# A change to a kernel

A Trainium2 kernel in raw Bass. Each change is traced through the code before it is run; then its result is given, and at the end why.

## The inputs

From the reference program:

~~~python
kernel_name = 'mk_adj_ffn_d1_adj_r2_9a0968'
~~~

The reference program's inputs, by name, type and shape:

~~~text
x: float32 [512, 128]
adj: int32 [512, 512]
L0_gnn_h_neigh: float32 [512, 128]
L0_gnn_Wq: float32 [128, 128]
L0_gnn_bq: float32 [128]
L0_gnn_Wk: float32 [128, 128]
L0_gnn_bk: float32 [128]
L0_gnn_Wv: float32 [128, 128]
L0_gnn_bv: float32 [128]
L0_gnn_Wo: float32 [128, 128]
L0_gnn_bo: float32 [128]
L0_gnn_E: float32 [2, 128]
L0_ffn_w1s: float32 [255, 128]
L0_ffn_b1s: float32 [255]
L0_ffn_w2s: float32 [255, 128, 128]
L0_ffn_b2s: float32 [255, 128]
~~~

## The kernel

This version passes the check below. Parts that the changes do not touch are left out, as marked.

~~~python
from contextlib import ExitStack
import concourse.bass as bass
from concourse import mybir
F32 = mybir.dt.float32
I32 = mybir.dt.int32
F16 = mybir.dt.float16
BF16 = mybir.dt.bfloat16
AX_X = mybir.AxisListType.X
ALU = mybir.AluOpType
ACT = mybir.ActivationFunctionType
P = 128
N_TOK = 512
N_NEIGH = 512
D = 128
HEADS = 8
DH = D // HEADS
TILES = N_TOK // P
NT = N_NEIGH // P
UNITS = TILES * HEADS
DEPTH = 7
LEVELS = DEPTH + 1
NODES = 2 ** LEVELS - 1
NODES_PAD = 2 ** LEVELS
LEAVES = 2 ** DEPTH
LEAF0 = LEAVES - 1
EPS = 1e-5
MASKED = 1e9
SCALE = float(DH) ** -0.5
RING = 4
W2_PARTS = 4
HALF = 4
STEP = 2 * HALF
BY_DVE = (2, 3)
BY_ACT = STEP - sum(BY_DVE)
SUMS = STEP
SUMMED_AFTER = ((), (0, 1), (2,), (3,))
STORED_AFTER = ((), (), (0, 1), (2, 3))
LAG = 2
PARTS = 3
PAIRS = ((0, 0), (0, 1), (0, 2), (1, 0), (1, 1), (2, 0))
STACK = len(PAIRS) * DH
K_RUNS = ((0, 3, 0, 1), (3, 2, 0, 1), (5, 1, 0, 1))
Q_RUNS = ((0, 1, 0, 3), (3, 1, 1, 2), (5, 1, 2, 1))
Q_SLICES = ((0, P), (P, N_TOK))
TILE_SLICES = tuple((lo // P, hi // P) for lo, hi in Q_SLICES)
GROUPS = ((0, 2), (2, 4))
BIASES = 2 * D + NODES
BV, BO, B1 = 0, D, 2 * D
def list_entries(nc, engine, nodes, at):
    at = nc.s_assert_within(at, 0, TILES * NODES_PAD - STEP,
                            skip_runtime_bounds_check_because="at is a multiple of STEP inside the lists")
    _, found = nc.values_load_multi_w_load_instructions(
        nodes[0:1, bass.ds(at, STEP)], engines=(engine,), min_val=0, max_val=NODES,
        skip_runtime_bounds_check_because="entries are node numbers, NODES past the list's end")
    return found
def list_lengths(nc, engine, entries):
    _, lengths = nc.values_load_multi_w_load_instructions(
        entries[0:1, 0:TILES], engines=(engine,), min_val=STEP, max_val=NODES_PAD)
    return lengths
# ... lines 60 to 67 left out
def gnn_ffn_kernel(nc, x, adj, neigh_t, w_t, cols, rows, w1_t, w2_t, b2, k_parts, q_parts, x1_rows, out):
    with ExitStack() as ctx:
        def sb(name, shape, dt=F32):
            return ctx.enter_context(nc.sbuf_tensor(name, shape, dt))
        def ps(name):
            return ctx.enter_context(nc.psum_tensor(name, [P, 512], F32))
        def sem(name):
            return ctx.enter_context(nc.semaphore(name))
        def view(tensor, lo, size, dt, pattern, **dims):
            return tensor.rearrange("p a n -> p (a n)").bitcast(dt)[:, lo:lo + size].rearrange(pattern, **dims)
        w2 = sb("w2", [P, NODES_PAD, D])
        x_sb = sb("x_sb", [P, TILES, D])
        mask = sb("mask", [P, TILES, N_NEIGH], BF16)
        msg = sb("msg", [P, N_NEIGH])
        w_sb = sb("w_sb", [P, 4, D])
        col_sb = sb("col_sb", [P, 4])
        row_sb = sb("row_sb", [P, BIASES])
# ... lines 85 to 88 left out
        before = sb("before", [P, P], F16)
# ... lines 90 to 100 left out
        h_sb, o_sb = (row_pair[:, i, :].rearrange("p (t d) -> p t d", d=D) for i in range(2))
        h_t = sb("h_t", [P, N_TOK])
        early = sb("early", [P, 2 * HEADS + PARTS, N_NEIGH], BF16)
        k_st = early[:, 0:HEADS, :]
        q_st = early[:, HEADS:2 * HEADS, :]
        k_p = early[:, 2 * HEADS:, :]
        q_p = sb("q_p", [P, PARTS, N_TOK], BF16)
        v_st = sb("v_st", [P, NT, HEADS, PARTS, DH], BF16)
        prob = sb("prob", [P, RING, N_NEIGH])
# ... lines 110 to 113 left out
        o_t = sb("o_t", [P, N_TOK])
        x1 = sb("x1", [P, TILES, D])
        sides = sb("sides", [P, TILES, LEAVES, 2], F16)
# ... lines 117 to 133 left out
        adj_sb = prob[:].bitcast(I32)
        k_f, q_f, v_f = o_t[:], x1[:].rearrange("p t d -> p (t d)"), o_sb[:].rearrange("p t d -> p (t d)")
# ... lines 136 to 141 left out
        h_p = view(q_p[:], 0, TILES * 2 * D, F16, "p (t i d) -> p t i d", i=2, d=D)
# ... lines 143 to 146 left out
        s_ps = ctx.enter_context(nc.psum_tensor("s_ps", [P, 4, 512], F32))
        score_ps = [s_ps[:, i, :] for i in range(2)]
        o_ps = [s_ps[:, 2 + i, 0:HEADS * PARTS * DH] for i in range(2)]
        turn_ps = [ps(f"turn_ps{i}") for i in range(2)]
        aux_ps = ps("aux_ps")
        misc_ps = ps("misc_ps")
        product_ps = [[s_ps[:, j, 0:D] for j in range(HALF)],
                      [b[:, 0:D] for b in (turn_ps[0], turn_ps[1], aux_ps, misc_ps)]]
        x_in, adj_in, w_in, neigh_in = sem("x_in"), sem("adj_in"), sem("w_in"), sem("neigh_in")
        col_in, row_in, b2_zero, b2_in, w1_in = (
            sem("col_in"), sem("row_in"), sem("b2_zero"), sem("b2_in"), sem("w1_in"))
        w2_in = [sem(f"w2_in{i}") for i in range(W2_PARTS)]
        consts, consts2, msg_ready, mask_ready = sem("consts"), sem("consts2"), sem("msg_ready"), sem("mask_ready")
        veps_ready, rstd_ready, h_ready, ht_ready = (
            sem("veps_ready"), sem("rstd_ready"), sem("h_ready"), sem("ht_ready"))
        x_biased, k_split, v_split = sem("x_biased"), sem("k_split"), sem("v_split")
        q_split, q_done, q_out, q_stacked = (
            [sem(f"{what}{i}") for i in range(len(Q_SLICES))] for what in ("q_split", "q_done", "q_out", "q_stacked"))
        k_done, h_turned, v_done = sem("k_done"), sem("h_turned"), sem("v_done")
        k_out, k_stacked = sem("k_out"), sem("k_stacked")
        scored, masked, exped, turned, hi_moved, lo_moved, summed = (
            sem("scored"), sem("masked"), sem("exped"), sem("turned"), sem("hi_moved"), sem("lo_moved"),
            sem("summed"))
# ... lines 170 to 193 left out
        def stack(eng, dst, src, runs, stacked, lo=0, hi=512):
            parts = src.rearrange("i (c h) n -> (i c) h n", h=HEADS)
            for r, n, i, times in runs:
                rows = parts[i * DH:(i + n) * DH, :, lo:hi]
                if times > 1:
                    rows = rows.unsqueeze(0).to_broadcast([times, n * DH, HEADS, hi - lo])
                eng.dma_start(dst[r * DH:(r + n * times) * DH, :, lo:hi], rows).then_inc(stacked, 16)
        def by_act(half):
            first = (HALF - BY_DVE[0]) * half
            return [(first + j - BY_DVE[half], j) for j in range(BY_DVE[half], HALF)]
        @block.sync
        def _(sp):
            sp.dma_start(msg[:], neigh_t).then_inc(neigh_in, 16)
            sp.dma_start(x_sb[:], x.rearrange("(t p) d -> p t d", p=P)).then_inc(x_in, 16)
            sp.dma_start(adj_sb, adj.rearrange("(t p) n -> p t n", p=P)).then_inc(adj_in, 16)
            sp.wait_ge(k_split, 2 * PARTS)
            sp.dma_start(k_parts.rearrange("i p n -> p i n"), k_p[:]).then_inc(k_out, 16)
            for i, (lo, hi) in enumerate(Q_SLICES):
                sp.wait_ge(q_split[i], 2 * PARTS)
                sp.dma_start(q_parts.rearrange("i p n -> p i n")[:, :, lo:hi], q_p[:, :, lo:hi]).then_inc(q_out[i], 16)
                if i == 0:
                    sp.wait_ge(k_out, 16)
                    stack(sp, k_st, k_parts, K_RUNS, k_stacked)
                sp.wait_ge(q_out[i], 16)
                stack(sp, q_st, q_parts, Q_RUNS, q_stacked[i], lo, hi)
            sp.wait_ge(k_stacked, 16 * len(K_RUNS))
            sp.wait_ge(b2_zero, 1)
            sp.dma_start(b2_sb[:, 0, :], b2[0:P, :]).then_inc(b2_in, 16)
            sp.dma_start(b2_sb[0:NODES - P, 1, :], b2[P:NODES, :]).then_inc(b2_in, 16)
            per = NODES_PAD // W2_PARTS
            for i in range(W2_PARTS):
                n0, n1 = i * per, min((i + 1) * per, NODES)
                sp.dma_start(w2[:, n0:n1, :], w2_t[:, n0 * D:n1 * D].rearrange("p (n o) -> p n o", o=D)
                             ).then_inc(w2_in[i], 16)
        @block.gpsimd
        def _(pool):
            nc.gpsimd.memset(ident[:], 0.0).then_inc(consts, 1)
            nc.gpsimd.memset(mhalf[:], -0.5).then_inc(consts, 1)
            pool.wait_ge(consts, 1)
            nc.gpsimd.affine_select(out=ident[:], in_=ident[:], compare_op=ALU.not_equal, fill=1.0,
                                    base=0, pattern=[[-1, P]], channel_multiplier=1).then_inc(consts, 1)
            nc.gpsimd.memset(b2_sb[:], 0.0).then_inc(b2_zero, 1)
            nc.gpsimd.memset(zero_col[:], 0.0).then_inc(zero_ready, 1)
            pool.wait_ge(consts, 3)
            for i, (t0, t1) in enumerate(TILE_SLICES):
                pool.wait_ge(veps_ready, i + 1)
                nc.gpsimd.tensor_tensor(rstd[:, t0:t1], veps[:, t0:t1], mhalf[:, t0:t1], ALU.pow
                                        ).then_inc(rstd_ready, 1)
            pool.wait_ge(row_in, 16)
            pool.wait_ge(h_ready, 2)
            nc.gpsimd.tensor_tensor(x_sb[:], x_sb[:], row_sb[:, BO:BO + D].unsqueeze(1).to_broadcast([P, TILES, D]),
                                    ALU.add).then_inc(x_biased, 1)
            for i in range(PARTS - 1):
                pool.wait_ge(v_split, 2 * i + 2)
                nc.gpsimd.tensor_tensor(v_f.rearrange("p (a c) -> p a c", c=DH),
                                        v_f.rearrange("p (a c) -> p a c", c=DH),
                                        v_st[:, :, :, i, :].rearrange("p m h c -> p (m h) c"),
                                        ALU.subtract).then_inc(v_split, 1)
            nc.gpsimd.memset(ones_h[:], 1.0).then_inc(consts2, 1)
            nc.gpsimd.memset(w2[:, NODES:NODES_PAD, :], 0.0).then_inc(consts2, 1)
            nc.gpsimd.memset(path[:], 0.0).then_inc(consts2, 1)
            nc.gpsimd.memset(before[:], 1.0).then_inc(consts2, 1)
            pool.wait_ge(consts2, 4)
            nc.gpsimd.memset(path[:, :, 0:1], 1.0).then_inc(consts2, 1)
            nc.gpsimd.affine_select(out=before[:], in_=before[:], compare_op=ALU.is_gt, fill=0.0,
# ... lines 259 to 295 left out
            tile_turns(nc, pool, list_lengths(nc, pool.engine, entries), nodes, add_scaled, store)
            pool.wait_ge(stored, 16 * TILES)
        @block.scalar
        def _(act):
            act.dma_start(col_sb[:], cols).then_inc(col_in, 16)
            act.dma_start(w_sb[:], w_t.rearrange("p (m o) -> p m o", m=4)).then_inc(w_in, 16)
            act.preload_act_table(ACT.Exp)
            act.dma_start(row_sb[:], rows.to_broadcast([P, BIASES])).then_inc(row_in, 16)
            act.dma_start(w1_sb[:], w1_t).then_inc(w1_in, 16)
            act.wait_ge(k_done, 1)
            nc.scalar.activation(k_f, aux_ps[:], ACT.Identity, bias=col_sb[:, 1:2]).then_inc(k_split, 1)
            for i in range(PARTS):
                act.wait_ge(k_split, 2 * i + 1)
                nc.scalar.activation(k_p[:, i, :], k_f, ACT.Copy).then_inc(k_split, 1)
            for i in range(PARTS):
                act.wait_ge(v_split, 2 * i + 1)
                nc.scalar.activation(v_st[:, :, :, i, :].rearrange("p m h c -> p (m h) c"),
                                     v_f.rearrange("p (a c) -> p a c", c=DH), ACT.Copy).then_inc(v_split, 1)
            for u in range(UNITS + LAG):
                if u >= LAG:
# ... lines 316 to 320 left out
                if u < UNITS:
                    t, h = divmod(u, HEADS)
                    act.wait_ge(masked, u + 1)
                    nc.scalar.activation(prob[:, u % RING, :], prob[:, u % RING, :], ACT.Exp,
                                         bias=negmax[:, t, h:h + 1], scale=-1.0,
                                         accum_out=psums[:, t, h:h + 1]).then_inc(exped, 1)
            act.preload_act_table(ACT.Gelu)
# ... lines 328 to 337 left out
            act.wait_ge(zero_ready, 1)
            act.wait_ge(summed, UNITS)
            act.wait_ge(lo_moved, UNITS)
            for i in range(len(Q_SLICES)):
                act.wait_ge(q_stacked[i], 16 * len(Q_RUNS))
            act.wait_ge(k_out, 16)
# ... lines 344 to 382 left out
        def _(pe):
            def keep_busy(n):
                for _ in range(n):
                    nc.tensor.matmul(s_ps[:, 3, :], ones_h[:], count_row[:], start=True, stop=True)
            def transposes(bank, src, done, t0=0, t1=TILES):
                for t in range(t0, t1):
                    last = nc.tensor.transpose(bank[:, t * P:(t + 1) * P], src[:, t, :], ident[:])
                last.then_inc(done, 1)
            pe.wait_ge(consts, 3)
            pe.wait_ge(w_in, 16)
            pe.wait_ge(msg_ready, 1)
            nc.tensor.matmul(aux_ps[:], w_sb[:, 1, :], msg[:], start=True, stop=True).then_inc(k_done, 1)
            for i, ((lo, hi), (t0, t1)) in enumerate(zip(Q_SLICES, TILE_SLICES)):
                pe.wait_ge(h_ready, i + 1)
                transposes(turn_ps[i], h_sb, h_turned, t0, t1)
                if i == 1:
                    for m in range(NT):
                        last = nc.tensor.matmul(turn_ps[0][:, m * D:(m + 1) * D], msg[:, m * P:(m + 1) * P],
                                                w_sb[:, 2, :], start=True, stop=True)
                    last.then_inc(v_done, 1)
                    pe.wait_ge(k_split, 1)
                pe.wait_ge(ht_ready, i + 1)
                nc.tensor.matmul((misc_ps, aux_ps)[i][:, 0:hi - lo], w_sb[:, 0, :], h_t[:, lo:hi],
                                 start=True, stop=True).then_inc(q_done[i], 1)
            def scores(u):
                t, h = divmod(u, HEADS)
                if u >= 2:
                    pe.wait_ge(masked, u - 1)
                if u == HEADS:
                    pe.wait_ge(q_stacked[1], 16 * len(Q_RUNS))
                nc.tensor.matmul(score_ps[u % 2], q_st[0:STACK, h, t * P:(t + 1) * P], k_st[0:STACK, h, :],
                                 start=True, stop=True).then_inc(scored, 1)
            def weighted_values(u):
                t, h = divmod(u, HEADS)
                pe.wait_ge(lo_moved, u + 1)
                if h == 0 and t >= 2:
                    pe.wait_ge(o_moved, t - 1)
                for i in range(2):
                    for m in range(NT):
                        last = nc.tensor.matmul(o_ps[t % 2][:, h * PARTS * DH:(h + 1) * PARTS * DH],
                                                prob_t[:, u % 2, i, m * P:(m + 1) * P],
                                                v_st[:, m, h].rearrange("p i c -> p (i c)"),
                                                start=(i == 0 and m == 0), stop=(i == 1 and m == NT - 1))
                last.then_inc(summed, 1)
            pe.wait_ge(k_stacked, 16 * len(K_RUNS))
            pe.wait_ge(q_stacked[0], 16 * len(Q_RUNS))
            scores(0)
            scores(1)
            for u in range(UNITS):
                if u + 2 < UNITS:
                    scores(u + 2)
# ... lines 434 to 436 left out
                if u == 0:
                    pe.wait_ge(v_split, 1)
                if u == 1:
                    pe.wait_ge(ht_ready, 2)
# ... lines 441 to 444 left out
                if u == LAG:
                    pe.wait_ge(v_split, 2 * PARTS)
                if u >= LAG:
                    weighted_values(u - LAG)
            for u in range(UNITS - LAG, UNITS):
# ... lines 450 to 457 left out
            for i, (t0, t1) in enumerate(GROUPS):
                pe.wait_ge(ot_ready, i + 1)
                for t in range(t0, t1):
                    last = nc.tensor.matmul((misc_ps, aux_ps)[i][:, t * D:(t + 1) * D], o_t[:, t * P:(t + 1) * P],
                                            w_sb[:, 3, :], start=True, stop=True)
# ... lines 463 to 576 left out
        def _(dve):
# ... lines 578 to 590 left out
            def normalise(src, nth, t0=0, t1=TILES):
                dve.wait_ge(rstd_ready, nth)
                for t in range(t0, t1):
                    ins = nc.vector.tensor_scalar(h_sb[:, t, :], src[:, t, :], mv[:, t, 0:1],
                                                  rstd[:, t:t + 1], ALU.subtract, ALU.mult)
                ins.then_inc(h_ready, 1)
            def split(src, parts, done, at=0):
                for i in range(len(parts)):
                    nc.vector.tensor_copy(parts[i], src).then_inc(done, 1)
                    at += 1
                    if i < len(parts) - 1:
                        dve.wait_ge(done, at)
                        nc.vector.tensor_tensor(src, src, parts[i], ALU.subtract).then_inc(done, 1)
                        at += 1
                        dve.wait_ge(done, at)
            for half in range(2):
                dve.sem_inc(added[half], STEP)
            dve.wait_ge(neigh_in, 16)
            dve.wait_ge(col_in, 16)
            nc.vector.tensor_scalar(msg[:], msg[:], col_sb[:, 3:4], None, ALU.add).then_inc(msg_ready, 1)
            dve.wait_ge(x_in, 16)
            for t0, t1 in TILE_SLICES:
                statistics(x_sb, t0, t1)
            def turn_back(i):
                lo, hi = Q_SLICES[i]
                dve.wait_ge(h_turned, i + 1)
                nc.vector.tensor_copy(h_t[:, lo:hi], turn_ps[i][:, lo:hi]).then_inc(ht_ready, 1)
            def key_rest(i):
                dve.wait_ge(k_split, 2 * i + 2)
                nc.vector.tensor_tensor(k_f, k_f, k_p[:, i, :], ALU.subtract).then_inc(k_split, 1)
            def query_parts(i):
                lo, hi = Q_SLICES[i]
                dve.wait_ge(q_done[i], 1)
                nc.vector.tensor_scalar(q_f[:, lo:hi], (misc_ps, aux_ps)[i][:, 0:hi - lo], col_sb[:, 0:1], -SCALE,
                                        ALU.add, ALU.mult).then_inc(q_split[i], 1)
                dve.wait_ge(q_split[i], 1)
                split(q_f[:, lo:hi], [q_p[:, j, lo:hi] for j in range(PARTS)], q_split[i], 1)
            normalise(x_sb, 1, *TILE_SLICES[0])
            key_rest(0)
            turn_back(0)
            normalise(x_sb, 2, *TILE_SLICES[1])
            key_rest(1)
            query_parts(0)
            turn_back(1)
            dve.wait_ge(v_done, 1)
            dve.wait_ge(row_in, 16)
            nc.vector.tensor_tensor(v_f.rearrange("p (m d) -> p m d", d=D),
                                    turn_ps[0][:].rearrange("p (m d) -> p m d", d=D),
                                    row_sb[:, BV:BV + D].unsqueeze(1).to_broadcast([P, NT, D]), ALU.add
                                    ).then_inc(v_split, 1)
            query_parts(1)
            dve.wait_ge(adj_in, 16)
            nc.vector.tensor_scalar(mask[:], adj_sb, 0.0, MASKED, ALU.is_equal, ALU.mult).then_inc(mask_ready, 1)
            dve.wait_ge(mask_ready, 1)
            for u in range(UNITS + LAG):
                if u < UNITS:
                    t, h = divmod(u, HEADS)
                    dve.wait_ge(scored, u + 1)
                    if u >= RING:
                        dve.wait_ge(turned, u - RING + 1)
                    nc.vector.tensor_tensor_reduce(out=prob[:, u % RING, :], in0=score_ps[u % 2],
                                                   in1=mask[:, t, :], scale=1.0, scalar=3.0e38,
                                                   op0=ALU.add, op1=ALU.min,
                                                   accum_out=negmax[:, t, h:h + 1]).then_inc(masked, 1)
                if u >= LAG:
                    v = u - LAG
# ... lines 657 to 789 left out
_INS = ("x", "adj", "neigh_t", "w_t", "cols", "rows", "w1_t", "w2_t", "b2")
def kernel(**inputs):
# ... lines 792 to 795 left out
    by_channel = np.arange(D).reshape(HEADS, DH).T.reshape(-1)
    wq, wk = g["L0_gnn_Wq"][by_channel], g["L0_gnn_Wk"][by_channel]
    bq, bk = g["L0_gnn_bq"][by_channel], g["L0_gnn_bk"][by_channel]
    laid = {
# ... lines 800 to 803 left out
        "cols": np.stack([bq, bk, g["L0_gnn_E"][0], g["L0_gnn_E"][1]], axis=1),
# ... lines 805 to 810 left out
    arrays, args = {}, []
    for name in _INS:
        a = np.ascontiguousarray(laid[name])
        arrays[f"in_{name}"] = a
        args.append(nc.dram_tensor(f"in_{name}", a.shape, mybir.dt.from_np(a.dtype), kind="ExternalInput").ap())
    for name in ("k_parts", "q_parts"):
        args.append(nc.dram_tensor(name, (PARTS, D, 512), BF16, kind="Internal").ap())
    args.append(nc.dram_tensor("x1_rows", (N_TOK, D), F32, kind="Internal").ap())
    args.append(nc.dram_tensor("out_x", (N_TOK, D), F32, kind="ExternalOutput").ap())
# ... lines 820 to 823 left out
~~~

## The check

Each version is built for the chip and then run in the instruction-level simulator with its race detector on. The run must end, and the outputs must be finite and agree with the reference within bounds. A version can fail by a data race, a semaphore race, a deadlock, NaN or inf, wrong values, a read of memory that it has not written, or a refusal by the build. The simulator fills memory that was never written with NaN and refuses most reads of bytes that still belong to an earlier tile. The race detector takes semaphore waits and drains, with what follows from them, as order. Queue order serves between TensorE's matmuls and transposes, except in the row-tile case below; on another engine it does not order a compute instruction's write after an earlier compute instruction's read, whatever the distance. It also counts as data races, when nothing orders them, two engines on one PSUM bank and 32-partition quadrant, reads included; two matmuls from different row tiles of one tiling mode into one bank and quadrant; and two Pool instructions in which different Q7 cores both read or both write the same 16 partitions, the cores being counted from each operand's start partition. A wait on an engine's compute instruction covers its earlier compute instructions. Most reads of SBUF or PSUM bytes last written under another tensor's name are refused, padding included.

## Change 1, to the kernel above

~~~diff
--- before.py
+++ after.py
@@ -36,14 +36,19 @@
 SUMMED_AFTER = ((), (0, 1), (2,), (3,))
 STORED_AFTER = ((), (), (0, 1), (2, 3))
 LAG = 2
+LATE = (2, 6)
+WARM_UP = 12
 PARTS = 3
-PAIRS = ((0, 0), (0, 1), (0, 2), (1, 0), (1, 1), (2, 0))
-STACK = len(PAIRS) * DH
-K_RUNS = ((0, 3, 0, 1), (3, 2, 0, 1), (5, 1, 0, 1))
-Q_RUNS = ((0, 1, 0, 3), (3, 1, 1, 2), (5, 1, 2, 1))
+SIDE = 2
+BANDS = 4
+BAND = P // BANDS
+PRODUCTS = ((0, 0), (0, 1), (1, 2))
+SPLIT_AT = 3 * (NODES_PAD // W2_PARTS)
 Q_SLICES = ((0, P), (P, N_TOK))
 TILE_SLICES = tuple((lo // P, hi // P) for lo, hi in Q_SLICES)
 GROUPS = ((0, 2), (2, 4))
+WQ, WK, WV, WO = 0, SIDE, 2 * SIDE, 2 * SIDE + 1
+BQ, BK, EDGE = 0, SIDE, 2 * SIDE
 BIASES = 2 * D + NODES
 BV, BO, B1 = 0, D, 2 * D
 def list_entries(nc, engine, nodes, at):
@@ -65,7 +70,7 @@
             turn(s, list_entries(nc, eng.engine, nodes, e - start + s * NODES_PAD), e)
         after(s, end)
         start = end
-def gnn_ffn_kernel(nc, x, adj, neigh_t, w_t, cols, rows, w1_t, w2_t, b2, k_parts, q_parts, x1_rows, out):
+def gnn_ffn_kernel(nc, x, adj, neigh_t, w_t, cols, rows, w1_t, w2_t, b2, x1_rows, out):
     with ExitStack() as ctx:
         def sb(name, shape, dt=F32):
             return ctx.enter_context(nc.sbuf_tensor(name, shape, dt))
@@ -79,8 +84,13 @@
         x_sb = sb("x_sb", [P, TILES, D])
         mask = sb("mask", [P, TILES, N_NEIGH], BF16)
         msg = sb("msg", [P, N_NEIGH])
-        w_sb = sb("w_sb", [P, 4, D])
-        col_sb = sb("col_sb", [P, 4])
+        w_sb = sb("w_sb", [P, 2 * SIDE + 2, D])
+        col_sb = sb("col_sb", [P, 2 * SIDE + 2])
+        lane = sb("lane", [P, 1], I32)
+        odd = sb("odd", [P, 1], I32)
+        from_even = sb("from_even", [P, 1])
+        from_odd = sb("from_odd", [P, 1])
+        bq_scaled = sb("bq_scaled", [P, SIDE])
         row_sb = sb("row_sb", [P, BIASES])
         w1_sb = sb("w1_sb", [P, NODES])
         b2_sb = sb("b2_sb", [P, 2, D])
@@ -100,11 +110,7 @@
         row_pair = sb("row_pair", [P, 2, TILES * D])
         h_sb, o_sb = (row_pair[:, i, :].rearrange("p (t d) -> p t d", d=D) for i in range(2))
         h_t = sb("h_t", [P, N_TOK])
-        early = sb("early", [P, 2 * HEADS + PARTS, N_NEIGH], BF16)
-        k_st = early[:, 0:HEADS, :]
-        q_st = early[:, HEADS:2 * HEADS, :]
-        k_p = early[:, 2 * HEADS:, :]
-        q_p = sb("q_p", [P, PARTS, N_TOK], BF16)
+        early = sb("early", [P, SUMS + 1, TILES * D])
         v_st = sb("v_st", [P, NT, HEADS, PARTS, DH], BF16)
         prob = sb("prob", [P, RING, N_NEIGH])
         prob_t = sb("prob_t", [P, 2, 2, N_NEIGH], F16)
@@ -113,6 +119,7 @@
         live = sb("live", [P, TILES, HEADS])
         o_t = sb("o_t", [P, N_TOK])
         x1 = sb("x1", [P, TILES, D])
+        h_p = sb("h_p", [P, TILES, 2, D], F16)
         sides = sb("sides", [P, TILES, LEAVES, 2], F16)
         path = sb("path", [P, TILES, NODES_PAD], F16)
         path_s = sb("path_s", [P, TILES, NODES_PAD], F16)
@@ -131,25 +138,34 @@
         counts_sb = sb("counts_sb", [P, 2, TILES + 1])
         entries = sb("entries", [1, TILES], I32)
         token_s = sb("token_s", [P, TILES], I32)
-        adj_sb = prob[:].bitcast(I32)
-        k_f, q_f, v_f = o_t[:], x1[:].rearrange("p t d -> p (t d)"), o_sb[:].rearrange("p t d -> p (t d)")
+        k_st = view(early[:], 0, 2 * SIDE * N_NEIGH, BF16, "p (i g n) -> p i g n", i=2, g=SIDE)
+        q_st = view(early[:], 2 * SIDE * N_NEIGH, 3 * SIDE * N_TOK, BF16, "p (i g n) -> p i g n", i=3, g=SIDE)
+        spare = w2[:, SPLIT_AT:, :]
+        adj_sb = view(spare, 0, TILES * N_NEIGH, I32, "p (t n) -> p t n", n=N_NEIGH)
+        k_f = view(spare, 2048, SIDE * N_NEIGH, F32, "p (g n) -> p g n", g=SIDE)
+        k_r = view(spare, 3072, SIDE * N_NEIGH, F32, "p (g n) -> p g n", g=SIDE)
+        q_f = view(spare, 4096, SIDE * N_TOK, F32, "p (g n) -> p g n", g=SIDE)
+        q_r = view(spare, 5120, SIDE * N_TOK, F32, "p (g n) -> p g n", g=SIDE)
+        k_0 = view(spare, 2 * 6144, SIDE * N_NEIGH, BF16, "p (g n) -> p g n", g=SIDE)
+        k_1 = view(spare, 2 * 6656, SIDE * N_NEIGH, BF16, "p (g n) -> p g n", g=SIDE)
+        idle = early[:, 0, :].bitcast(BF16)[:, 0:N_NEIGH]
+        v_f = o_sb[:].rearrange("p t d -> p (t d)")
         perm = view(prob[:], 0, TILES * N_TOK, F16, "p (t s) -> p t s", s=N_TOK)
         chosen = view(prob[:], TILES * N_TOK, 2 * TILES * NODES_PAD, F16, "p (c k) -> p c k", c=2)
         nodes = view(row_pair[0:1], 0, TILES * NODES_PAD, I32, "p (a n) -> p (a n)", a=1)
         scores_b = view(mask[:], 0, TILES * NODES_PAD, F32, "p (t n) -> p t n", n=NODES_PAD)
         prod = prob_t[:].rearrange("p a b n -> p (a b n)").bitcast(F32).rearrange("p (t n) -> p t n", n=NODES_PAD)
         coef_t = prod.rearrange("p t n -> p (t n)").rearrange("p (c n) -> p c n", c=2)
-        h_p = view(q_p[:], 0, TILES * 2 * D, F16, "p (t i d) -> p t i d", i=2, d=D)
         place_l = o_t[:].rearrange("p (t n) -> p t n", n=LEAVES)
         hs_t = msg
         acc = view(early[:], 0, (SUMS + 1) * TILES * D, F32, "p (j t d) -> p j t d", t=TILES, d=D)
         result = x1
         s_ps = ctx.enter_context(nc.psum_tensor("s_ps", [P, 4, 512], F32))
-        score_ps = [s_ps[:, i, :] for i in range(2)]
-        o_ps = [s_ps[:, 2 + i, 0:HEADS * PARTS * DH] for i in range(2)]
+        score_ps = [s_ps[:, i, :] for i in range(RING)]
         turn_ps = [ps(f"turn_ps{i}") for i in range(2)]
         aux_ps = ps("aux_ps")
         misc_ps = ps("misc_ps")
+        o_ps = [b[:, 0:HEADS * PARTS * DH] for b in (aux_ps, misc_ps)]
         product_ps = [[s_ps[:, j, 0:D] for j in range(HALF)],
                       [b[:, 0:D] for b in (turn_ps[0], turn_ps[1], aux_ps, misc_ps)]]
         x_in, adj_in, w_in, neigh_in = sem("x_in"), sem("adj_in"), sem("w_in"), sem("neigh_in")
@@ -159,11 +175,15 @@
         consts, consts2, msg_ready, mask_ready = sem("consts"), sem("consts2"), sem("msg_ready"), sem("mask_ready")
         veps_ready, rstd_ready, h_ready, ht_ready = (
             sem("veps_ready"), sem("rstd_ready"), sem("h_ready"), sem("ht_ready"))
-        x_biased, k_split, v_split = sem("x_biased"), sem("k_split"), sem("v_split")
-        q_split, q_done, q_out, q_stacked = (
-            [sem(f"{what}{i}") for i in range(len(Q_SLICES))] for what in ("q_split", "q_done", "q_out", "q_stacked"))
-        k_done, h_turned, v_done = sem("k_done"), sem("h_turned"), sem("v_done")
-        k_out, k_stacked = sem("k_out"), sem("k_stacked")
+        x_biased, v_split, v_done, h_turned, idle_ready = (
+            sem("x_biased"), sem("v_split"), sem("v_done"), sem("h_turned"), sem("idle_ready"))
+        lane_ready, sides_ready, bq_ready = sem("lane_ready"), sem("sides_ready"), sem("bq_ready")
+        k_done = sem("k_done")
+        k_moved, k_first, k_second, k_third = (
+            [sem(f"{what}{g}") for g in range(SIDE)] for what in ("k_moved", "k_first", "k_second", "k_third"))
+        q_done, q_moved, q_first, q_second, q_mixed, q_third = (
+            [sem(f"{what}{i}") for i in range(len(Q_SLICES))]
+            for what in ("q_done", "q_moved", "q_first", "q_second", "q_mixed", "q_third"))
         scored, masked, exped, turned, hi_moved, lo_moved, summed = (
             sem("scored"), sem("masked"), sem("exped"), sem("turned"), sem("hi_moved"), sem("lo_moved"),
             sem("summed"))
@@ -191,38 +211,31 @@
             for what in ("multiplied", "multiplied_last", "added", "scaled", "pooled"))
         tile_done, stored = sem("tile_done"), sem("stored")
         block = ctx.enter_context(nc.Block())
-        def stack(eng, dst, src, runs, stacked, lo=0, hi=512):
-            parts = src.rearrange("i (c h) n -> (i c) h n", h=HEADS)
-            for r, n, i, times in runs:
-                rows = parts[i * DH:(i + n) * DH, :, lo:hi]
-                if times > 1:
-                    rows = rows.unsqueeze(0).to_broadcast([times, n * DH, HEADS, hi - lo])
-                eng.dma_start(dst[r * DH:(r + n * times) * DH, :, lo:hi], rows).then_inc(stacked, 16)
         def by_act(half):
             first = (HALF - BY_DVE[0]) * half
             return [(first + j - BY_DVE[half], j) for j in range(BY_DVE[half], HALF)]
         @block.sync
         def _(sp):
+            sp.dma_start(x_sb[:], x.rearrange("(t p) d -> p t d", p=P)).then_inc(x_in, 16)
             sp.dma_start(msg[:], neigh_t).then_inc(neigh_in, 16)
-            sp.dma_start(x_sb[:], x.rearrange("(t p) d -> p t d", p=P)).then_inc(x_in, 16)
             sp.dma_start(adj_sb, adj.rearrange("(t p) n -> p t n", p=P)).then_inc(adj_in, 16)
-            sp.wait_ge(k_split, 2 * PARTS)
-            sp.dma_start(k_parts.rearrange("i p n -> p i n"), k_p[:]).then_inc(k_out, 16)
-            for i, (lo, hi) in enumerate(Q_SLICES):
-                sp.wait_ge(q_split[i], 2 * PARTS)
-                sp.dma_start(q_parts.rearrange("i p n -> p i n")[:, :, lo:hi], q_p[:, :, lo:hi]).then_inc(q_out[i], 16)
-                if i == 0:
-                    sp.wait_ge(k_out, 16)
-                    stack(sp, k_st, k_parts, K_RUNS, k_stacked)
-                sp.wait_ge(q_out[i], 16)
-                stack(sp, q_st, q_parts, Q_RUNS, q_stacked[i], lo, hi)
-            sp.wait_ge(k_stacked, 16 * len(K_RUNS))
             sp.wait_ge(b2_zero, 1)
             sp.dma_start(b2_sb[:, 0, :], b2[0:P, :]).then_inc(b2_in, 16)
             sp.dma_start(b2_sb[0:NODES - P, 1, :], b2[P:NODES, :]).then_inc(b2_in, 16)
+            sp.wait_ge(adj_in, 16)
+            sp.wait_ge(w1_in, 16)
             per = NODES_PAD // W2_PARTS
             for i in range(W2_PARTS):
                 n0, n1 = i * per, min((i + 1) * per, NODES)
+                if n0 == SPLIT_AT:
+                    sp.wait_ge(mask_ready, 2)
+                    for g in range(SIDE):
+                        sp.wait_ge(k_first[g], 2)
+                        sp.wait_ge(k_third[g], 1)
+                    for part in range(len(Q_SLICES)):
+                        sp.wait_ge(q_second[part], 1)
+                        sp.wait_ge(q_mixed[part], 1)
+                        sp.wait_ge(q_third[part], 1)
                 sp.dma_start(w2[:, n0:n1, :], w2_t[:, n0 * D:n1 * D].rearrange("p (n o) -> p n o", o=D)
                              ).then_inc(w2_in[i], 16)
         @block.gpsimd
@@ -232,6 +245,7 @@
             pool.wait_ge(consts, 1)
             nc.gpsimd.affine_select(out=ident[:], in_=ident[:], compare_op=ALU.not_equal, fill=1.0,
                                     base=0, pattern=[[-1, P]], channel_multiplier=1).then_inc(consts, 1)
+            nc.gpsimd.iota(lane[:], [[1, 1]], base=0, channel_multiplier=1).then_inc(lane_ready, 1)
             nc.gpsimd.memset(b2_sb[:], 0.0).then_inc(b2_zero, 1)
             nc.gpsimd.memset(zero_col[:], 0.0).then_inc(zero_ready, 1)
             pool.wait_ge(consts, 3)
@@ -239,16 +253,19 @@
                 pool.wait_ge(veps_ready, i + 1)
                 nc.gpsimd.tensor_tensor(rstd[:, t0:t1], veps[:, t0:t1], mhalf[:, t0:t1], ALU.pow
                                         ).then_inc(rstd_ready, 1)
-            pool.wait_ge(row_in, 16)
-            pool.wait_ge(h_ready, 2)
-            nc.gpsimd.tensor_tensor(x_sb[:], x_sb[:], row_sb[:, BO:BO + D].unsqueeze(1).to_broadcast([P, TILES, D]),
-                                    ALU.add).then_inc(x_biased, 1)
             for i in range(PARTS - 1):
                 pool.wait_ge(v_split, 2 * i + 2)
                 nc.gpsimd.tensor_tensor(v_f.rearrange("p (a c) -> p a c", c=DH),
                                         v_f.rearrange("p (a c) -> p a c", c=DH),
                                         v_st[:, :, :, i, :].rearrange("p m h c -> p (m h) c"),
                                         ALU.subtract).then_inc(v_split, 1)
+            pool.wait_ge(q_first[1], 1)
+            nc.gpsimd.tensor_tensor(q_st[:, 1, :, P:], q_f[:, :, P:], q_st[:, 0, :, P:], ALU.subtract
+                                    ).then_inc(q_second[1], 1)
+            pool.wait_ge(row_in, 16)
+            pool.wait_ge(h_ready, 2)
+            nc.gpsimd.tensor_tensor(x_sb[:], x_sb[:], row_sb[:, BO:BO + D].unsqueeze(1).to_broadcast([P, TILES, D]),
+                                    ALU.add).then_inc(x_biased, 1)
             nc.gpsimd.memset(ones_h[:], 1.0).then_inc(consts2, 1)
             nc.gpsimd.memset(w2[:, NODES:NODES_PAD, :], 0.0).then_inc(consts2, 1)
             nc.gpsimd.memset(path[:], 0.0).then_inc(consts2, 1)
@@ -298,19 +315,41 @@
         @block.scalar
         def _(act):
             act.dma_start(col_sb[:], cols).then_inc(col_in, 16)
-            act.dma_start(w_sb[:], w_t.rearrange("p (m o) -> p m o", m=4)).then_inc(w_in, 16)
+            act.dma_start(w_sb[:], w_t.rearrange("p (m o) -> p m o", o=D)).then_inc(w_in, 16)
             act.preload_act_table(ACT.Exp)
             act.dma_start(row_sb[:], rows.to_broadcast([P, BIASES])).then_inc(row_in, 16)
             act.dma_start(w1_sb[:], w1_t).then_inc(w1_in, 16)
-            act.wait_ge(k_done, 1)
-            nc.scalar.activation(k_f, aux_ps[:], ACT.Identity, bias=col_sb[:, 1:2]).then_inc(k_split, 1)
-            for i in range(PARTS):
-                act.wait_ge(k_split, 2 * i + 1)
-                nc.scalar.activation(k_p[:, i, :], k_f, ACT.Copy).then_inc(k_split, 1)
-            for i in range(PARTS):
+            def keys(g):
+                act.wait_ge(k_done, g + 1)
+                nc.scalar.activation(k_0[:, g, :], score_ps[g], ACT.Identity, bias=col_sb[:, BK + g:BK + g + 1]
+                                     ).then_inc(k_moved[g], 1)
+                nc.scalar.activation(k_f[:, g, :], score_ps[g], ACT.Identity, bias=col_sb[:, BK + g:BK + g + 1]
+                                     ).then_inc(k_moved[g], 1)
+            def key_second(g):
+                act.wait_ge(k_first[g], 2)
+                nc.scalar.activation(k_1[:, g, :], k_r[:, g, :], ACT.Copy).then_inc(k_second[g], 1)
+            def query(i, g, bank):
+                lo, hi = Q_SLICES[i]
+                act.wait_ge(q_done[i], (SIDE, g + 1)[i])
+                nc.scalar.activation(q_f[:, g, lo:hi], bank, ACT.Identity, bias=bq_scaled[:, g:g + 1], scale=-SCALE
+                                     ).then_inc(q_moved[i], 1)
+            def query_first(i):
+                lo, hi = Q_SLICES[i]
+                act.wait_ge(q_moved[i], SIDE)
+                nc.scalar.activation(q_st[:, 0, :, lo:hi], q_f[:, :, lo:hi], ACT.Copy).then_inc(q_first[i], 1)
+            def value_part(i):
                 act.wait_ge(v_split, 2 * i + 1)
                 nc.scalar.activation(v_st[:, :, :, i, :].rearrange("p m h c -> p (m h) c"),
                                      v_f.rearrange("p (a c) -> p a c", c=DH), ACT.Copy).then_inc(v_split, 1)
+            act.wait_ge(col_in, 16)
+            keys(0)
+            act.wait_ge(bq_ready, 1)
+            for g in range(SIDE):
+                query(0, g, turn_ps[1][:, g * P:(g + 1) * P])
+            query_first(0)
+            key_second(0)
+            keys(1)
+            value_part(0)
             for u in range(UNITS + LAG):
                 if u >= LAG:
                     v = u - LAG
@@ -324,6 +363,16 @@
                     nc.scalar.activation(prob[:, u % RING, :], prob[:, u % RING, :], ACT.Exp,
                                          bias=negmax[:, t, h:h + 1], scale=-1.0,
                                          accum_out=psums[:, t, h:h + 1]).then_inc(exped, 1)
+                if u == 0:
+                    value_part(1)
+                if u == 1:
+                    key_second(1)
+                if u == 2:
+                    query(1, 0, misc_ps[:, P:])
+                    value_part(2)
+                if u == 3:
+                    query(1, 1, misc_ps[:, P:])
+                    query_first(1)
             act.preload_act_table(ACT.Gelu)
             for i, (t0, t1) in enumerate(GROUPS):
                 act.wait_ge(o_turned, i + 1)
@@ -338,9 +387,6 @@
             act.wait_ge(zero_ready, 1)
             act.wait_ge(summed, UNITS)
             act.wait_ge(lo_moved, UNITS)
-            for i in range(len(Q_SLICES)):
-                act.wait_ge(q_stacked[i], 16 * len(Q_RUNS))
-            act.wait_ge(k_out, 16)
             for j in range(1, SUMS):
                 nc.scalar.activation(acc[:, j], zero_col[:].unsqueeze(2).to_broadcast([P, TILES, D]), ACT.Copy
                                      ).then_inc(acc_zero, 1)
@@ -388,33 +434,59 @@
                 for t in range(t0, t1):
                     last = nc.tensor.transpose(bank[:, t * P:(t + 1) * P], src[:, t, :], ident[:])
                 last.then_inc(done, 1)
+            def queries(i, g, bank):
+                lo, hi = Q_SLICES[i]
+                nc.tensor.matmul(bank, w_sb[:, WQ + g, :], h_t[:, lo:hi], start=True, stop=True
+                                 ).then_inc(q_done[i], 1)
+            pe.wait_ge(idle_ready, 1)
+            for _ in range(WARM_UP):
+                nc.tensor.matmul(score_ps[3], idle[:, 0:P], idle, start=True, stop=True)
             pe.wait_ge(consts, 3)
             pe.wait_ge(w_in, 16)
             pe.wait_ge(msg_ready, 1)
-            nc.tensor.matmul(aux_ps[:], w_sb[:, 1, :], msg[:], start=True, stop=True).then_inc(k_done, 1)
-            for i, ((lo, hi), (t0, t1)) in enumerate(zip(Q_SLICES, TILE_SLICES)):
-                pe.wait_ge(h_ready, i + 1)
-                transposes(turn_ps[i], h_sb, h_turned, t0, t1)
-                if i == 1:
-                    for m in range(NT):
-                        last = nc.tensor.matmul(turn_ps[0][:, m * D:(m + 1) * D], msg[:, m * P:(m + 1) * P],
-                                                w_sb[:, 2, :], start=True, stop=True)
-                    last.then_inc(v_done, 1)
-                    pe.wait_ge(k_split, 1)
-                pe.wait_ge(ht_ready, i + 1)
-                nc.tensor.matmul((misc_ps, aux_ps)[i][:, 0:hi - lo], w_sb[:, 0, :], h_t[:, lo:hi],
-                                 start=True, stop=True).then_inc(q_done[i], 1)
-            def scores(u):
-                t, h = divmod(u, HEADS)
-                if u >= 2:
-                    pe.wait_ge(masked, u - 1)
-                if u == HEADS:
-                    pe.wait_ge(q_stacked[1], 16 * len(Q_RUNS))
-                nc.tensor.matmul(score_ps[u % 2], q_st[0:STACK, h, t * P:(t + 1) * P], k_st[0:STACK, h, :],
-                                 start=True, stop=True).then_inc(scored, 1)
+            nc.tensor.matmul(score_ps[0], w_sb[:, WK, :], msg[:], start=True, stop=True).then_inc(k_done, 1)
+            pe.wait_ge(h_ready, 1)
+            transposes(turn_ps[0], h_sb, h_turned, *TILE_SLICES[0])
+            nc.tensor.matmul(score_ps[1], w_sb[:, WK + 1, :], msg[:], start=True, stop=True).then_inc(k_done, 1)
+            pe.wait_ge(ht_ready, 1)
+            for g in range(SIDE):
+                queries(0, g, turn_ps[1][:, g * P:(g + 1) * P])
+            for m in range(NT):
+                last = nc.tensor.matmul(score_ps[2][:, m * D:(m + 1) * D], msg[:, m * P:(m + 1) * P],
+                                        w_sb[:, WV, :], start=True, stop=True)
+            last.then_inc(v_done, 1)
+            pe.wait_ge(h_ready, 2)
+            transposes(misc_ps, h_sb, h_turned, *TILE_SLICES[1])
+            def scores(pair):
+                units = (2 * pair, 2 * pair + 1)
+                for u in units:
+                    if u >= RING:
+                        pe.wait_ge(masked, u - RING + 1)
+                for u in units:
+                    if u in (0, BANDS):
+                        pe.wait_ge(k_first[u // BANDS], 2)
+                        pe.wait_ge(k_third[u // BANDS], 1)
+                        pe.wait_ge(k_moved[u // BANDS], 2)
+                    if u in (0, HEADS):
+                        pe.wait_ge(q_first[u // HEADS], 1)
+                        pe.wait_ge(q_second[u // HEADS], 1)
+                        pe.wait_ge(q_third[u // HEADS], 1)
+                    if u == 2:
+                        pe.wait_ge(v_split, 1)
+                for i, (k, q) in enumerate(PRODUCTS):
+                    for u in units:
+                        t, h = divmod(u, HEADS)
+                        g, band = divmod(h, BANDS)
+                        rows = slice(band * BAND, (band + 1) * BAND)
+                        ins = nc.tensor.matmul(score_ps[u % RING], q_st[rows, q, g, t * P:(t + 1) * P],
+                                               k_st[rows, k, g, :], start=(i == 0), stop=(i == len(PRODUCTS) - 1))
+                        if i == len(PRODUCTS) - 1:
+                            ins.then_inc(scored, 1)
             def weighted_values(u):
                 t, h = divmod(u, HEADS)
                 pe.wait_ge(lo_moved, u + 1)
+                if (t, h) == (1, 0):
+                    pe.wait_ge(q_moved[1], SIDE)
                 if h == 0 and t >= 2:
                     pe.wait_ge(o_moved, t - 1)
                 for i in range(2):
@@ -424,28 +496,32 @@
                                                 v_st[:, m, h].rearrange("p i c -> p (i c)"),
                                                 start=(i == 0 and m == 0), stop=(i == 1 and m == NT - 1))
                 last.then_inc(summed, 1)
-            pe.wait_ge(k_stacked, 16 * len(K_RUNS))
-            pe.wait_ge(q_stacked[0], 16 * len(Q_RUNS))
             scores(0)
             scores(1)
             for u in range(UNITS):
-                if u + 2 < UNITS:
-                    scores(u + 2)
+                if u >= 2 and u % 2 == 0 and u + 2 < UNITS and u not in LATE:
+                    scores(u // 2 + 1)
                 pe.wait_ge(exped, u + 1)
                 if u >= 2:
                     pe.wait_ge(lo_moved, u - 1)
-                if u == 0:
-                    pe.wait_ge(v_split, 1)
                 if u == 1:
-                    pe.wait_ge(ht_ready, 2)
+                    pe.wait_ge(q_moved[0], SIDE)
                 for m in range(NT):
                     last = nc.tensor.transpose(turn_ps[u % 2][:, m * P:(m + 1) * P],
                                                prob[:, u % RING, m * P:(m + 1) * P], ident[:])
                 last.then_inc(turned, 1)
+                if u in (1, 2):
+                    if u == 1:
+                        pe.wait_ge(ht_ready, 2)
+                    else:
+                        pe.wait_ge(q_moved[1], 1)
+                    queries(1, u - 1, misc_ps[:, P:])
                 if u == LAG:
                     pe.wait_ge(v_split, 2 * PARTS)
                 if u >= LAG:
                     weighted_values(u - LAG)
+                if u in LATE:
+                    scores(u // 2 + 1)
             for u in range(UNITS - LAG, UNITS):
                 weighted_values(u)
             pe.wait_ge(consts2, 10)
@@ -459,7 +535,7 @@
                 pe.wait_ge(ot_ready, i + 1)
                 for t in range(t0, t1):
                     last = nc.tensor.matmul((misc_ps, aux_ps)[i][:, t * D:(t + 1) * D], o_t[:, t * P:(t + 1) * P],
-                                            w_sb[:, 3, :], start=True, stop=True)
+                                            w_sb[:, WO, :], start=True, stop=True)
                 last.then_inc(projected, 1)
             for i, (t0, t1) in enumerate(GROUPS):
                 keep_busy((11, 3)[i])
@@ -603,52 +679,88 @@
                         nc.vector.tensor_tensor(src, src, parts[i], ALU.subtract).then_inc(done, 1)
                         at += 1
                         dve.wait_ge(done, at)
+            def mixed(out, part, side, whole):
+                return nc.vector.scalar_tensor_tensor(out=out, in0=part, scalar=side[:, 0:1], in1=whole,
+                                                      op0=ALU.mult, op1=ALU.add)
+            nc.vector.memset(idle, 0.0).then_inc(idle_ready, 1)
+            dve.wait_ge(lane_ready, 1)
+            then(nc.vector.tensor_scalar(odd[:], lane[:], BAND // 2, None, ALU.bitwise_and))
+            nc.vector.tensor_scalar(from_odd[:], odd[:], 0.0, -1.0, ALU.is_gt, ALU.mult).then_inc(sides_ready, 1)
+            nc.vector.tensor_scalar(from_even[:], odd[:], 0.0, -1.0, ALU.is_equal, ALU.mult).then_inc(sides_ready, 1)
             for half in range(2):
                 dve.sem_inc(added[half], STEP)
-            dve.wait_ge(neigh_in, 16)
             dve.wait_ge(col_in, 16)
-            nc.vector.tensor_scalar(msg[:], msg[:], col_sb[:, 3:4], None, ALU.add).then_inc(msg_ready, 1)
+            nc.vector.tensor_scalar(bq_scaled[:], col_sb[:, BQ:BQ + SIDE], -SCALE, None, ALU.mult).then_inc(bq_ready, 1)
             dve.wait_ge(x_in, 16)
             for t0, t1 in TILE_SLICES:
                 statistics(x_sb, t0, t1)
-            def turn_back(i):
+            dve.wait_ge(neigh_in, 16)
+            nc.vector.tensor_scalar(msg[:], msg[:], col_sb[:, EDGE:EDGE + 1], None, ALU.add).then_inc(msg_ready, 1)
+            def turn_back(i, bank):
                 lo, hi = Q_SLICES[i]
                 dve.wait_ge(h_turned, i + 1)
-                nc.vector.tensor_copy(h_t[:, lo:hi], turn_ps[i][:, lo:hi]).then_inc(ht_ready, 1)
-            def key_rest(i):
-                dve.wait_ge(k_split, 2 * i + 2)
-                nc.vector.tensor_tensor(k_f, k_f, k_p[:, i, :], ALU.subtract).then_inc(k_split, 1)
-            def query_parts(i):
+                nc.vector.tensor_copy(h_t[:, lo:hi], bank).then_inc(ht_ready, 1)
+            def keys_first(g):
+                dve.wait_ge(k_moved[g], 2)
+                mixed(k_st[:, 0, g, :], k_0[:, g, :], from_odd, k_f[:, g, :]).then_inc(k_first[g], 1)
+                mixed(k_r[:, g, :], k_0[:, g, :], from_even, k_f[:, g, :]).then_inc(k_first[g], 1)
+            def keys_third(g):
+                dve.wait_ge(k_second[g], 1)
+                dve.wait_ge(k_first[g], 2)
+                mixed(k_st[:, 1, g, :], k_1[:, g, :], from_even, k_r[:, g, :]).then_inc(k_third[g], 1)
+            def query_mixed(i):
                 lo, hi = Q_SLICES[i]
-                dve.wait_ge(q_done[i], 1)
-                nc.vector.tensor_scalar(q_f[:, lo:hi], (misc_ps, aux_ps)[i][:, 0:hi - lo], col_sb[:, 0:1], -SCALE,
-                                        ALU.add, ALU.mult).then_inc(q_split[i], 1)
-                dve.wait_ge(q_split[i], 1)
-                split(q_f[:, lo:hi], [q_p[:, j, lo:hi] for j in range(PARTS)], q_split[i], 1)
-            normalise(x_sb, 1, *TILE_SLICES[0])
-            key_rest(0)
-            turn_back(0)
-            normalise(x_sb, 2, *TILE_SLICES[1])
-            key_rest(1)
-            query_parts(0)
-            turn_back(1)
+                dve.wait_ge(q_first[i], 1)
+                mixed(q_r[:, :, lo:hi], q_st[:, 0, :, lo:hi], from_odd, q_f[:, :, lo:hi]).then_inc(q_mixed[i], 1)
+            def query_third(i):
+                lo, hi = Q_SLICES[i]
+                dve.wait_ge(q_second[i], 1)
+                dve.wait_ge(q_mixed[i], 1)
+                mixed(q_st[:, 2, :, lo:hi], q_st[:, 1, :, lo:hi], from_odd, q_r[:, :, lo:hi]).then_inc(q_third[i], 1)
+            def masks(i):
+                t0, t1 = TILE_SLICES[i]
+                nc.vector.tensor_scalar(mask[:, t0:t1], adj_sb[:, t0:t1], 0.0, MASKED, ALU.is_equal, ALU.mult
+                                        ).then_inc(mask_ready, 1)
+            for i, (t0, t1) in enumerate(TILE_SLICES):
+                normalise(x_sb, 1 + i, t0, t1)
+            dve.wait_ge(sides_ready, 2)
+            turn_back(0, turn_ps[0][:, 0:P])
+            keys_first(0)
+            dve.wait_ge(q_first[0], 1)
+            nc.vector.tensor_tensor(q_st[:, 1, :, 0:P], q_f[:, :, 0:P], q_st[:, 0, :, 0:P], ALU.subtract
+                                    ).then_inc(q_second[0], 1)
+            query_mixed(0)
+            query_third(0)
+            keys_third(0)
+            dve.wait_ge(adj_in, 16)
+            masks(0)
             dve.wait_ge(v_done, 1)
             dve.wait_ge(row_in, 16)
             nc.vector.tensor_tensor(v_f.rearrange("p (m d) -> p m d", d=D),
-                                    turn_ps[0][:].rearrange("p (m d) -> p m d", d=D),
+                                    score_ps[2].rearrange("p (m d) -> p m d", d=D),
                                     row_sb[:, BV:BV + D].unsqueeze(1).to_broadcast([P, NT, D]), ALU.add
                                     ).then_inc(v_split, 1)
-            query_parts(1)
-            dve.wait_ge(adj_in, 16)
-            nc.vector.tensor_scalar(mask[:], adj_sb, 0.0, MASKED, ALU.is_equal, ALU.mult).then_inc(mask_ready, 1)
-            dve.wait_ge(mask_ready, 1)
             for u in range(UNITS + LAG):
+                if u in (0, HEADS):
+                    dve.wait_ge(mask_ready, 1 + u // HEADS)
+                if u == 1:
+                    keys_first(1)
+                if u == 2:
+                    turn_back(1, misc_ps[:, P:])
+                if u == 3:
+                    keys_third(1)
+                if u == 4:
+                    masks(1)
+                if u == 5:
+                    query_mixed(1)
+                if u == 7:
+                    query_third(1)
                 if u < UNITS:
                     t, h = divmod(u, HEADS)
                     dve.wait_ge(scored, u + 1)
                     if u >= RING:
                         dve.wait_ge(turned, u - RING + 1)
-                    nc.vector.tensor_tensor_reduce(out=prob[:, u % RING, :], in0=score_ps[u % 2],
+                    nc.vector.tensor_tensor_reduce(out=prob[:, u % RING, :], in0=score_ps[u % RING],
                                                    in1=mask[:, t, :], scale=1.0, scalar=3.0e38,
                                                    op0=ALU.add, op1=ALU.min,
                                                    accum_out=negmax[:, t, h:h + 1]).then_inc(masked, 1)
@@ -793,15 +905,15 @@
     import concourse.bacc as bacc
     from concourse.bass_utils import run_bass_kernel_spmd as run
     g = {k: np.asarray(v) for k, v in inputs.items()}
-    by_channel = np.arange(D).reshape(HEADS, DH).T.reshape(-1)
-    wq, wk = g["L0_gnn_Wq"][by_channel], g["L0_gnn_Wk"][by_channel]
-    bq, bk = g["L0_gnn_bq"][by_channel], g["L0_gnn_bk"][by_channel]
+    twice = np.repeat(np.arange(HEADS).reshape(HEADS, 1, 1) * DH + np.arange(DH), 2, axis=1).reshape(-1)
+    wq, wk = g["L0_gnn_Wq"][twice], g["L0_gnn_Wk"][twice]
+    bq, bk = (g[name][twice].reshape(SIDE, P) for name in ("L0_gnn_bq", "L0_gnn_bk"))
     laid = {
         "x": g["x"],
         "adj": g["adj"],
         "neigh_t": g["L0_gnn_h_neigh"].T,
         "w_t": np.concatenate([wq.T, wk.T, g["L0_gnn_Wv"].T, g["L0_gnn_Wo"].T], axis=1),
-        "cols": np.stack([bq, bk, g["L0_gnn_E"][0], g["L0_gnn_E"][1]], axis=1),
+        "cols": np.stack([*bq, *bk, g["L0_gnn_E"][1], g["L0_gnn_E"][0]], axis=1),
         "rows": np.concatenate([g["L0_gnn_bv"], g["L0_gnn_bo"], g["L0_ffn_b1s"]])[None],
         "w1_t": g["L0_ffn_w1s"].T,
         "w2_t": g["L0_ffn_w2s"].transpose(1, 0, 2).reshape(D, NODES * D),
@@ -813,8 +925,6 @@
         a = np.ascontiguousarray(laid[name])
         arrays[f"in_{name}"] = a
         args.append(nc.dram_tensor(f"in_{name}", a.shape, mybir.dt.from_np(a.dtype), kind="ExternalInput").ap())
-    for name in ("k_parts", "q_parts"):
-        args.append(nc.dram_tensor(name, (PARTS, D, 512), BF16, kind="Internal").ap())
     args.append(nc.dram_tensor("x1_rows", (N_TOK, D), F32, kind="Internal").ap())
     args.append(nc.dram_tensor("out_x", (N_TOK, D), F32, kind="ExternalOutput").ap())
     gnn_ffn_kernel(nc, *args)
~~~

### Trace

1. The diff, hunk by hunk.
- Constants: `LATE`, `WARM_UP`, `SIDE`, `BANDS`, `BAND = 32`, `PRODUCTS`, `SPLIT_AT = 192`; the stacking runs go.
- Signature and `kernel`: DRAM `k_parts`, `q_parts` go; `w_t` has 6 blocks, `cols` 6 columns.
- SBUF: `w_sb`, `col_sb` grow; `lane`, `odd`, `from_even`, `from_odd`, `bq_scaled`, `h_p` are new; `early` becomes [P, 9, 512] F32; `q_p` goes.
- Views: `k_st`, `q_st`, `idle` in `early`; `adj_sb`, `k_f`, `k_r`, `q_f`, `q_r`, `k_0`, `k_1` in `w2`.
- PSUM: `score_ps` takes all four banks of `s_ps`; `o_ps` moves to `aux_ps`, `misc_ps`.
- Semaphores: new `k_*`, `q_*`, `idle_ready`, `lane_ready`, `sides_ready`, `bq_ready`.
- SP: stacking goes; waits precede the last `w2` part.
- Pool: `iota`, `q_second[1]`, a later `x_biased`.
- ACT: `keys`, `key_second`, `query`, `query_first`, `value_part`, some inside the unit loop.
- PE: warm-up, new projections, paired row-tile `scores`.
- DVE: `mixed` and helpers, some inside the unit loop.

2. Views. `k_st` takes 2*2*512 = 2048 bf16 and `q_st` starts at 2048 with 3072, ending at 5120 bf16 = 2560 F32 words of the 4608 in `early`. `spare` has 64*128 = 8192 words: adj 0..2048, `k_f` to 3072, `k_r` to 4096, `q_f` to 5120, `q_r` to 6144, `k_0` to 6656, `k_1` to 7168. The Pool memset of node 255 starts at word 8064. No overlap. SBUF shrinks overall (`q_p` frees 3072 bytes, `early` 1024; `h_p` adds 2048, `w_sb` 1024).

3. Does the split give the six products? `from_odd` is -1 where `lane & 16`, else 0. `k_st[0]` is k0 on even halves and k-k0 = k1 on odd ones. `k_r` is k-k0 | k, `k_1` is k1 | k0, so `k_st[1]` is k2 | k0. `q_st` is (q0|q0), (q1|q1), (q0|q2). The pairs (0,0), (0,1), (1,2) give k0q0+k1q0, k0q1+k1q1, k2q0+k0q2: all of `PAIRS`. `twice` repeats each head's 16 channels within 32 rows, so `g, band = divmod(h, BANDS)` addresses it correctly. The query bias is `bq * -SCALE` beside `scale=-SCALE`, matching the old form.

4. Columns: `np.stack([*bq, *bk, E[1], E[0]])` puts E[1] at column 4 = `EDGE`, as the old column 3. Weight blocks are 0-1, 2-3, 4, 5, matching `WQ`, `WK`, `WV`, `WO`.

5. Is `idle` overwritten while the warm-up reads it? It shares bytes with `k_st[:, 0, 0]`. `keys_first(0)` waits `k_moved[0] >= 2`, ACT waits `k_done >= 1`, and that matmul follows the warm-up on PE. Ordered.

6. Last `w2` part. adj is covered by `mask_ready >= 2`; `k_f`, `k_0` by `k_first[g] >= 2`; ACT's read of `k_r` by `k_third`, behind `k_second`; `k_1` by `k_third`. `q_f` is read by ACT (before `q_first`), by the subtractions (`q_second`) and by `q_mixed`; `q_r` by `q_third`. All are waited on.

7. Can the unit loops block each other? PE at u=1 waits `ht_ready >= 2`, given by DVE at u=2 before it needs `scored` 3, which `scores(1)` already supplies. PE at u=2 queries after `q_moved[1] >= 1`, from ACT at u=2, whose own `q_done[1] >= 1` came from PE at u=1. `scores(2)` then needs `k_third[1]`, given by DVE at u=3 with `scored` 4 available. `scores(4)` at u=6 needs `q_third[1]`; DVE gives it at u=7 before waiting for `scored` 8, which `scores(3)` supplies. The last issue is u=28, pair 15, so all 32 units are scored. `v_split` counts 1 DVE, 2 ACT, 3 Pool, 4 ACT, 5 Pool, 6 ACT. No cycle.

8. Row tiles. Unit u writes bank `u % RING` from band `u % 4`, so one bank always receives scores from one row tile. A pair uses two different banks. Two row tiles never meet in a bank here.

9. Banks shared with other engines, one by one. `turn_ps[0]`: DVE read it before `ht_ready` 1, waited by PE. `turn_ps[1]`: `q_moved[0] >= SIDE` at u=1. `misc_ps`: `ht_ready >= 2`, `q_moved[1] >= 1`, then `q_moved[1] >= SIDE` at (1, 0). `score_ps[2]` holds the values, read by DVE; `if u == 2: pe.wait_ge(v_split, 1)` closes it. `score_ps[0]` is read by ACT's `keys(0)`; at u=0 `k_moved[0] >= 2` closes it.

10. What closes `score_ps[1]`? PE writes the second key projection there: `nc.tensor.matmul(score_ps[1], w_sb[:, WK + 1, :], ...)`. ACT's `keys(1)` reads it twice, incrementing `k_moved[1]`. Then `scores(0)` has units 0 and 1, and unit 1 writes `score_ps[1]` with `start=True`. Its waits: neither unit reaches `u >= RING`; u=0 gives `k_first[0]`, `k_third[0]`, `k_moved[0]`, `q_first[0]`, `q_second[0]`, `q_third[0]`; u=1 matches none of `(0, BANDS)`, `(0, HEADS)`, `2`. `k_moved[1]` is first waited at u=4, in `scores(2)`.

11. Is the order implied some other way? ACT's order is `keys(0)`, `query` twice, `query_first(0)`, `key_second(0)`, `keys(1)`, `value_part(0)`. The latest ACT increment behind unit 1's waits is `k_second[0]`, through DVE's `keys_third(0)`. That comes from the instruction before `keys(1)`, so it covers neither read. DVE's first wait on `k_moved[1]` is `keys_first(1)` at its u=1, after the pre-loop increments used by PE. PE's earlier waits (`h_ready` 2, `ht_ready` 1) involve DVE work that depends on no later ACT work. PE does not wait on Pool's `q_second[1]` until unit 8. Nothing orders the reads before the write.

12. Size of the window: `keys(1)` is two 512-element activations issued after `key_second(0)`, while DVE needs only one `mixed` over 512 elements after `k_second[0]` before PE may go. The Trainium skill's PSUM page says that a TensorE write and a ScalarE read on one bank and quadrant at once is a collision, and that the hardware does not arbitrate. Whether or not the bytes change before they are read, the pair is unordered.

13. Remaining places. `o_ps` now shares banks with the final projection; the `o_moved` and transpose lines between are left out, so nothing is claimed. `keep_busy` writes `s_ps[:, 3]`; DVE's read of unit 31 there precedes `exped` 32, which PE waits for. `acc` zeroing waits `summed >= UNITS`, behind all reads of `k_st`, `q_st`.

14. Weighing. Layout, arithmetic and loop progress hold on the printed lines. The one fault is certain on every schedule as missing order: ACT's `keys(1)` reads of `score_ps[1]` against PE's unit 1 scores. Wrong keys for heads 4 to 7 could follow, but the race would be reported first. The forecast is a data race on a PSUM bank.

Verdict before the run: it fails with a data race (chance of passing: 4 in 100).

### Result

The version failed with a data race.

~~~text
PsumBankConflict: PSUM bank conflict (core 0): PE WRITE(s_ps) and the earlier Activation READ(s_ps) both use PSUM bank 1, partitions 0-31, and nothing orders them: the earlier instruction is Activation instruction #12 and engine PE is only synchronized with Activation instructions through #10.
Prior Instruction I-385 : ACT Activation out=[dt.float32@w2_set+27136:[[32768, 128], [1, 512]]] in=[dt.float32@s_ps_set+512:[[2048, 128], [1, 512]], dt.float32@col_sb_set+3:[[6, 128], [1, 1]], 1, 0] func=ActivationFunctionType.Identity  update:S[k_moved1]++1
Current Instruction I-911 :  PE Matmult out=[dt.float32@s_ps_set+512:[[2048, 128], [1, 512]]] in=[dt.bfloat16@early_set+294912:[[9216, 32], [1, 512]], dt.bfloat16@early_set+296960:[[9216, 32], [1, 128]]] start_tensor_calc=True stop_tensor_calc=False tile_size=(32, 128) tile_position=(32, 0) 
~~~

## Trying a fix

Steps 10 and 11 found this. Bank 1 is `score_ps[1]`; `col_sb_set+3` is `BK + 1`. Activation #12 is the second read of `keys(1)`, and #10 is `key_second(0)`. Unit 1 needs `k_moved[1]` at 2 before its first matmul, so the bank's first score must wait there.

~~~diff
--- before.py
+++ after.py
@@ -467,5 +467,6 @@
                         pe.wait_ge(k_first[u // BANDS], 2)
                         pe.wait_ge(k_third[u // BANDS], 1)
-                        pe.wait_ge(k_moved[u // BANDS], 2)
+                    if u < SIDE:
+                        pe.wait_ge(k_moved[u], 2)
                     if u in (0, HEADS):
                         pe.wait_ge(q_first[u // HEADS], 1)
~~~

Count 2 on `k_moved[1]` covers both activations of `keys(1)`, and unit 0 keeps its wait on `k_moved[0]`. The second key projection precedes `scores(0)` on PE, and `keys(1)` needs no score, so no cycle forms. Unit 4 loses nothing, since PE has already waited for that count. Banks 0, 2 and 3 check out. The remaining risk is a hidden fault where `aux_ps` and `misc_ps` are reused in left-out lines. Chance of passing: 84 in 100.

The patched version passed the check.

The run confirms that the added wait cures the race in the simulator and that the paired start still makes progress; it was not run on a chip. The moved line keeps unit 0's wait and drops a repeated one at unit 4. It orders one matmul more than the race asks for: unit 0's first matmul writes only bank 0 and stands before unit 1's first in the PE queue, and it now also waits for both reads of `keys(1)`. Every later matmul of the pair stands behind unit 1's first, so it has to follow those reads in any case.

## Why change 1 failed

The deciding rule is that a TensorE write and a ScalarE read on one bank and quadrant need an order. It stands in the check and in the Trainium skill's PSUM page. Before the change the key projection went to `aux_ps`, and `pe.wait_ge(k_split, 1)` held back the query matmul that reused it; the score banks held no projection.

A chip would be exposed too: by that page an overlap gives wrong read data and an error status, and the matmul also overwrites the projection. Whether the two overlap in time was not run.

The trace in hindsight. The forecast was right. Step 10 decided it by listing unit 1's waits, and step 11 placed the boundary at the right instruction. Both hold after a recount. The pass of the patched version bears out, for the simulator, what steps 2 to 9 concluded on the views, the row tiles, the other shared banks and the loop progress. It also covers the new `o_ps` banks, which step 13 left open because lines are left out. The wrong keys for heads 4 to 7 in step 14 were not observed, since the failing run reported the race.

To carry over. When score banks double as scratch for earlier projections, list for each bank the last access, read or write, by each other engine, and find an order that covers it before the first score write, by a wait or by what follows from other waits. A wait keyed to a group's first use (u=0 or 4) does not protect a bank that is reused earlier (u=1).
